# A change to a kernel

A Trainium2 kernel in raw Bass for eight cores. Each change is traced through the code before it is run; then its result is given, and at the end why.

## The inputs

From the reference program:

~~~python
kernel_name = 'mk_recurrent_d1_jaxref_1024_c9a68d'
def setup_inputs(seed: int = 0):
    np.random.seed(seed)
    _w = jnp.asarray
    def _L0_attn_setup():
        import jax, jax.numpy as jnp
        import numpy as np
        B, L, E, H, G, W, D = (2, 4096, 1024, 16, 2, 256, 64)
        def _rope(q, k, sin, cos):
            qe, qo = (q[..., ::2], q[..., 1::2])
            ke, ko = (k[..., ::2], k[..., 1::2])
            q_rot = jnp.concatenate([qe * cos - qo * sin, qe * sin + qo * cos], axis=-1)
            k_rot = jnp.concatenate([ke * cos - ko * sin, ke * sin + ko * cos], axis=-1)
            return (q_rot, k_rot)
        key = jax.random.key(seed)
        ks = jax.random.split(key, 8)
        kv_dim = E // (H // G)
        s = 0.02
        return {'x': jax.random.normal(ks[0], (B, L, E), jnp.float32), 'Wq1': jax.random.normal(ks[1], (E, E), jnp.float32) * s, 'Wq2': jax.random.normal(ks[2], (E, E), jnp.float32) * s, 'Wk1': jax.random.normal(ks[3], (E, kv_dim), jnp.float32) * s, 'Wk2': jax.random.normal(ks[4], (E, kv_dim), jnp.float32) * s, 'Wv': jax.random.normal(ks[5], (E, kv_dim), jnp.float32) * s, 'Wout': jax.random.normal(ks[6], (E, E), jnp.float32) * s, 'bout': jnp.zeros((E,), jnp.float32), 'lq1': jnp.full((D,), 0.1, jnp.float32), 'lk1': jnp.full((D,), 0.1, jnp.float32), 'lq2': jnp.full((D,), -0.1, jnp.float32), 'lk2': jnp.full((D,), -0.1, jnp.float32)}
    _L0_attn_in = _L0_attn_setup()
    def _L0_ffn_setup():
        import jax, jax.numpy as jnp
        import numpy as np
        DIM = 1024
        HIDDEN = 3072
        SCALE = 1.0 / 127.0
        def _dequant(w_int, dtype):
            return w_int.astype(dtype) * jnp.asarray(SCALE, dtype)
        key = jax.random.key(seed)
        k_x, k_g, k_u, k_d = jax.random.split(key, 4)
        x = jax.random.normal(k_x, (4, 2048, DIM), dtype=jnp.float32)
        w_gate = jax.random.randint(k_g, (HIDDEN, DIM), -127, 128, dtype=jnp.int32)
        w_up = jax.random.randint(k_u, (HIDDEN, DIM), -127, 128, dtype=jnp.int32)
        w_down = jax.random.randint(k_d, (DIM, HIDDEN), -127, 128, dtype=jnp.int32)
        return {'x': x, 'w_gate': w_gate, 'w_up': w_up, 'w_down': w_down}
    _L0_ffn_in = _L0_ffn_setup()
    _d = {
        "L0_attn_x": _L0_attn_in["x"],
        "L0_attn_Wq1": _L0_attn_in["Wq1"],
        "L0_attn_Wq2": _L0_attn_in["Wq2"],
        "L0_attn_Wk1": _L0_attn_in["Wk1"],
        "L0_attn_Wk2": _L0_attn_in["Wk2"],
        "L0_attn_Wv": _L0_attn_in["Wv"],
        "L0_attn_Wout": _L0_attn_in["Wout"],
        "L0_attn_bout": _L0_attn_in["bout"],
        "L0_attn_lq1": _L0_attn_in["lq1"],
        "L0_attn_lk1": _L0_attn_in["lk1"],
        "L0_attn_lq2": _L0_attn_in["lq2"],
        "L0_attn_lk2": _L0_attn_in["lk2"],
        "L0_ffn_w_gate": _L0_ffn_in["w_gate"],
        "L0_ffn_w_up": _L0_ffn_in["w_up"],
        "L0_ffn_w_down": _L0_ffn_in["w_down"],
    }
    _x0 = _d["L0_attn_x"]
    _d["L0_attn_x"] = jax.random.normal(jax.random.fold_in(jax.random.key(seed), 1), (2, 16384, 1024), dtype=_x0.dtype)
    del _x0
    return _d
~~~

## The kernel

This version passes the check below. Parts that the changes do not touch are left out, as marked.

~~~python
import numpy as np
from contextlib import ExitStack
import concourse.bass as bass
import concourse.mybir as mybir
from concourse.bass_utils import run_bass_kernel_spmd
F32 = mybir.dt.float32
BF16 = mybir.dt.bfloat16
I32 = mybir.dt.int32
AF = mybir.ActivationFunctionType
ALU = mybir.AluOpType
AX = mybir.AxisListType
B, L, E, H, G, W, D = 2, 16384, 1024, 16, 2, 256, 64
HID = 3072
# ... lines 14 to 16 left out
AW = 2176
ACH = AW // 128
TGRP = 512
NGRP = QPC // TGRP
EPS = 1e-5
# ... lines 22 to 32 stand in the diff
NT = 2 * NW
# ... lines 34 to 51 left out
    t, half = divmod(j, 2)
# ... lines 53 to 63 left out
def build_nc():
# ... lines 65 to 70 left out
    wq_f = ap("wq_f", [NPS * 128, 2048], F32, "ExternalInput")
    wout = ap("wout", [E, E], F32, "ExternalInput")
    bout = ap("bout", [1, E], F32, "ExternalInput")
    lvec = ap("lvec", [1, 256], F32, "ExternalInput")
    wgu_i = ap("wgu_i", [24 * 128, 2048], I32, "ExternalInput")
    wd_i = ap("wd_i", [HID, E], I32, "ExternalInput")
    tcos = ap("tcos", [128, AW], F32, "ExternalInput")
    tsin = ap("tsin", [128, AW], F32, "ExternalInput")
    iden = ap("iden", [128, 128], F32, "ExternalInput")
    out = ap("out", [QPC, E], F32, "ExternalOutput")
    scr_gu = ap("scr_gu", [24 * 128, 2048], BF16, "Internal")
    scr_b = ap("scr_b", [3, E], BF16, "Internal")
    scr_q = ap("scr_q", [ACH, 128, 2, 1024], BF16, "Internal")
    with ExitStack() as ctx:
        sb = lambda n, s, d: ctx.enter_context(nc.sbuf_tensor(n, s, d))
        mksem = lambda n: ctx.enter_context(nc.semaphore(n))
        ident_sb = sb("ident_sb", [128, 128], BF16)
        zbias = sb("zbias", [128, 1], F32)
        epsb = sb("epsb", [128, 1], F32)
# ... lines 90 to 108 stand in the diff
        s_lb = mksem("s_lb")
        s_le = mksem("s_le")
        s_lc = mksem("s_lc")
        s_bo = mksem("s_bo")
# ... lines 113 to 119 stand in the diff
        s_amv = mksem("s_amv")
# ... lines 121 to 125 left out
        s_axv = mksem("s_axv")
        s_pj = mksem("s_pj")
        s_r1 = mksem("s_r1")
        s_r2 = mksem("s_r2")
        s_q1 = mksem("s_q1")
# ... lines 131 to 153 stand in the diff
            rstd = sb1("rstd", [128, NCK], F32)
            abias = sb1("abias", [128, NCK], F32)
            lv_sb = sb1("lv_sb", [1, 256], F32)
            dots = sb1("dots", [1, 130], F32)
            bo_sb = sb1("bo_sb", [128, 8], F32)
            bsp = [sb1(f"bsp{i}", [128, 8], BF16) for i in range(3)]
# ... lines 160 to 165 left out
            def chunk_src(i):
                if i < ACH:
# ... lines 168 to 191 stand in the diff
                    e.dma_start(out=ident_sb[:], in_=iden).then_inc(s_iden, 16)
                    def rsqrt(i):
                        e.wait_ge(s_amv, i + 1)
                        e.tensor_tensor(ve[:, i:i + 1], mvb[:, i, 1:2], epsb[:], ALU.add).then_inc(s_ave, 1)
                        e.wait_ge(s_ave, i + 1)
# ... lines 197 to 203 stand in the diff
                    e.wait_ge(s_bs, 1)
                    e.tensor_tensor(brem[0][:], bo_sb[:], bsp[0][:], ALU.subtract).then_inc(s_bs, 1)
                    e.wait_ge(s_bs, 2)
                    e.tensor_copy(bsp[1][:], brem[0][:]).then_inc(s_bs, 1)
                    e.wait_ge(s_bs, 3)
# ... lines 209 to 233 stand in the diff
                        if i >= 4:
                            e.wait_ge(s_axe, i - 3)
                        e.dma_start(out=xa_f32[i % 4][:], in_=chunk_src(i)).then_inc(s_xa[i % 4], 16)
# ... lines 237 to 251 stand in the diff
                            for i in range(4):
# ... lines 253 to 312 stand in the diff
                        e.wait_ge(s_axe, i + 1)
                        if i >= 2:
                            e.wait_ge(s_axv, i - 1)
                        for k in range(8):
                            ins = e.transpose(ps_x[i % 2][:, k, :], xa_tm[i % 2][:, k * 128:(k + 1) * 128],
                                              ident_sb[:])
                            if k == 7:
                                ins.then_inc(s_axt, 1)
# ... lines 321 to 327 stand in the diff
                        for half, ps in ((0, ps_e), (1, ps_o)):
                            for k in range(8):
                                w = wk_sb[:, k, half * 128:half * 128 + 128] if p == 0 else \
                                    wq_sb[:, p - 1, k, half * 128:half * 128 + 128]
                                ins = e.matmul(ps[pp % 2][:, 0:tn], w, xna_fm[tb % 2][:, k, 0:tn],
                                               start=(k == 0), stop=(k == 7))
                                if half == 1 and k == 7:
# ... lines 335 to 341 stand in the diff
                        for j in range(nj):
                            for k in range(8):
                                ins = e.matmul(ps_v[:, j * 128:(j + 1) * 128],
                                               xna_fm[tb % 2][:, k, j * 128:(j + 1) * 128], wv_sb[:, k, :],
                                               start=(k == 0), stop=(k == 7))
# ... lines 347 to 362 stand in the diff
                                     start=True, stop=True).then_inc(s_lb, 1)
                @blk.vector
                def _(e):
                    def stats(i):
                        buf = xa_f32[i % 4]
                        e.wait_ge(s_xa[i % 4], 16 * (i // 4 + 1))
                        e.bn_stats(bnb[:, i % 2, 0:6], buf[:, 0:512])
                        e.bn_stats(bnb[:, i % 2, 6:12], buf[:, 512:1024]).then_inc(s_ast, 1)
                        e.wait_ge(s_ast, i + 1)
                        e.bn_aggr(mvb[:, i, :], bnb[:, i % 2, :]).then_inc(s_amv, 1)
                    def shift(i):
                        e.wait_ge(s_ars, i + 1)
                        e.scalar_tensor_tensor(abias[:, i:i + 1], mvb[:, i, 0:1], -1.0, rstd[:, i:i + 1],
                                               ALU.mult, ALU.mult).then_inc(s_abi, 1)
                    def rope(tb, p):
# ... lines 378 to 388 stand in the diff
                        if pp >= 1:
                            e.wait_ge(s_q2, pp)
                        e.tensor_tensor(rt[2][:, 0:tn], pe, sn, ALU.mult)
                        e.tensor_tensor(rt[3][:, 0:tn], po, cs, ALU.mult).then_inc(s_r2, 1)
                    e.memset(zbias[:], 0.0)
                    e.memset(epsb[:], EPS)
                    e.memset(mhalf[:], -0.5)
# ... lines 396 to 421 stand in the diff
                            e.wait_ge(s_lc, 1)
                            e.tensor_scalar(lamt[:, 5:6], lamt[:, 4:5], 0.8, None, ALU.add).then_inc(s_lc, 1)
# ... lines 424 to 427 left out
                            for i in range(4):
                                ins = e.tensor_scalar(lamc[:, 2 * i + 1:2 * i + 2], lamt[:, 6:7], -1.0, None,
                                                      ALU.mult)
                                if i == 3:
                                    ins.then_inc(s_lamc, 1)
                @blk.scalar
                def _(e):
                    def normalise(i):
                        e.wait_ge(s_xa[i % 4], 16 * (i // 4 + 1))
                        e.wait_ge(s_abi, i + 1)
                        if i >= 2:
                            e.wait_ge(s_axt, i - 1)
                        e.activation(xa_tm[i % 2][:], xa_f32[i % 4][:], AF.Identity,
                                     bias=abias[:, i:i + 1], scale=rstd[:, i:i + 1]).then_inc(s_axe, 1)
                    def evict_x(i):
                        e.wait_ge(s_axt, i + 1)
                        e.activation(chunk_dst(i), ps_x[i % 2][:], AF.Identity,
                                     bias=zbias[:], scale=1.0).then_inc(s_axv, 1)
                    def convert(t):
                        e.wait_ge(s_ci[t % 3], 16 * (t // 3 + 1))
                        src = cin[t % 3][:]
# ... lines 449 to 502 stand in the diff
        s_st = mksem("s_st")
# ... lines 504 to 515 left out
        s_s = mksem("s_s")
# ... lines 517 to 529 left out
        with ExitStack() as c2:
            sb2 = lambda n, s, d: c2.enter_context(nc.sbuf_tensor(n, s, d))
# ... lines 532 to 538 stand in the diff
            mvb2 = sb2("mvb2", [128, 2], F32)
            ve2 = sb2("ve2", [128, 1], F32)
            rstd2 = sb2("rstd2", [128, 1], F32)
            abias2 = sb2("abias2", [128, 1], F32)
            tnh = [sb2(f"tnh{i}", [128, TGRP], F32) for i in range(2)]
# ... lines 544 to 550 stand in the diff
            rl = sb2("rl", [128, 4, 8], F32)
            p_sb = [sb2(f"p_sb{i}", [128, 2, 2, 256], BF16) for i in range(4)]
# ... lines 553 to 564 left out
                return (dd // 8) * 56 + 48 + dd % 8
# ... lines 566 to 577 stand in the diff
                        e.wait_ge(s_ve, c + 1)
                        if c >= 1:
                            e.wait_ge(s_xe, c)
# ... lines 581 to 586 stand in the diff
                        i = 4 * (u % 2)
                        p4 = p_sb[u % 4][:].rearrange("p h b k -> p (h b) k")
                        e.tensor_tensor(p4, p4, rl[:, (u // 2) % 4, i:i + 4].unsqueeze(2).to_broadcast([128, 4, 256]),
                                        ALU.mult).then_inc(s_sc, 1)
                    def add_x(j):
                        t, half = divmod(j, 2)
                        e.wait_ge(s_pr, j + 1)
                        e.wait_ge(s_xw[t % 3], 16 * (t // 3 + 1))
                        w = xw[t % 3][:, half * 512:(half + 1) * 512]
# ... lines 596 to 601 stand in the diff
                            signs((s - 2) // 2)
                            scale(s - 2)
# ... lines 604 to 607 left out
                def _(e):
                    def load_tile(i):
# ... lines 610 to 622 stand in the diff
                        e.dma_start(out=xw[t % 3][:],
                                    in_=x_ffn[t * 128:(t + 1) * 128, :]).then_inc(s_xw[t % 3], 16)
                    def store(t):
# ... lines 626 to 637 stand in the diff
                        if s % 16 == 10 and 2 <= (s + 22) // 16 < ACH:
                            load_q((s + 22) // 16)
# ... lines 640 to 651 left out
                def _(e):
                    def scores(u):
# ... lines 654 to 661 stand in the diff
                            for h in range(2):
# ... lines 663 to 667 left out
                                if p == 1 and h == 1:
                                    ins.then_inc(s_s, 1)
# ... lines 670 to 680 left out
                    def gate(i):
# ... lines 682 to 684 left out
                        e.wait_ge(s_w[i % 3], 16 * (i // 3 + 1))
# ... lines 686 to 699 left out
                    def down(dd, part):
                        grp, r = divmod(dd, 8)
                        tt, half = divmod(r, 2)
# ... lines 703 to 709 stand in the diff
# ... lines 710 to 718 left out
                    def transposes(u):
                        v = u // 2
                        e.wait_ge(s_A, u + 1)
                        if u % 2 == 0 and v >= 1:
                            e.wait_ge(s_Te, v)
                        for h in range(2):
                            for kb in range(2):
                                ins = e.transpose(ps_t[:, kb, h, u % 2, :],
                                                  d_sb[u % 4][:, h, kb * 128:(kb + 1) * 128], ident_sb[:])
                                if h == 1 and kb == 1:
                                    ins.then_inc(s_T, 1)
# ... lines 730 to 734 left out
                    def values(qd):
                        n = qd // 4
                        e.wait_ge(s_Te, 2 * qd + 2)
                        for kb in range(2):
                            for g in range(2):
                                ins = e.matmul(ps_m[64 * g:64 * g + 64, :],
                                               v_tm[:, n + kb, 64 * g:64 * g + 64],
                                               dT_sb[qd % 2][:, kb, g, :, :].rearrange("p a b -> p (a b)"),
                                               start=(kb == 0), stop=(kb == 1))
                                if kb == 1 and g == 1:
                                    ins.then_inc(s_av, 1)
                    def project_out(j):
                        t, half = divmod(j, 2)
# ... lines 748 to 753 stand in the diff
                            ins = e.matmul(ps_m[:], a_sb[t % 3][:, k, :],
                                           wout_sb[:, k, half * 512:(half + 1) * 512],
# ... lines 756 to 789 left out
                def _(e):
                    def maxima(u):
                        e.wait_ge(s_s, u + 1)
                        for h in range(2):
                            e.tensor_reduce(negm[:, u % 4, 2 * h:2 * h + 2], ps_s[(2 * u + h) % 3][:],
                                            AX.X, ALU.max, negate=True).then_inc(s_mx, 1)
# ... lines 796 to 800 left out
                    def combine(u):
# ... lines 802 to 804 left out
                        e.tensor_tensor(d_sb[u % 4][:], p_sb[u % 4][:, :, 0, :], p_sb[u % 4][:, :, 1, :],
                                        ALU.add).then_inc(s_A, 1)
# ... lines 807 to 814 left out
                    def gate_out(j):
# ... lines 816 to 819 left out
                        e.scalar_tensor_tensor(g, ps_m[:], C_DOWN, g, ALU.mult, ALU.mult).then_inc(s_pr, 1)
                    def evict_x(c):
                        e.wait_ge(s_xt, c + 1)
                        e.tensor_copy(xn_fm[(c // 4 + 1) % 2][:, :, (c % 4) * 128:(c % 4 + 1) * 128],
                                      ps_mx).then_inc(s_xv, 1)
                    def gate_in(s):
                        e.wait_ge(s_th, s + 1)
                        if is_m(s):
# ... lines 828 to 830 left out
                            e.scalar_tensor_tensor(u_sb[i % 2][:], tnh[s % 2][:], 1.0, ps_f[gate_use(i) % 3][:],
                                                   ALU.add, ALU.mult).then_inc(s_u, 1)
                        else:
# ... lines 834 to 837 left out
                            e.scalar_tensor_tensor(g_sb[t % 3][:, half * 512:(half + 1) * 512], tnh[s % 2][:], 1.0,
                                                   ps_f[down_use(dd) % 3][:], ALU.add, ALU.mult).then_inc(s_u, 1)
# ... lines 840 to 844 left out
                    def stats(c):
                        e.wait_ge(s_x, 16 * (c + 1))
                        e.bn_stats(bnb2[:, 0:6], xc[:, 0:512])
                        e.bn_stats(bnb2[:, 6:12], xc[:, 512:1024]).then_inc(s_st, 1)
# ... lines 849 to 940 left out
    wq_f = np.concatenate([_k_major(w, even(range(4 * s, 4 * s + 4)) + odd(range(4 * s, 4 * s + 4)))
                           for w in (wq1, wq2) for s in range(4)], axis=0)
# ... lines 943 to 973 left out
~~~

## The check

Each version is built for the chip and then run in the instruction-level simulator with its race detector on. The run must end, and the outputs must be finite and agree with the reference within bounds. A version can fail by a data race, a semaphore race, a deadlock, NaN or inf, wrong values, a read of memory that it has not written, or a refusal by the build. The simulator fills memory that was never written with NaN and refuses most reads of bytes that still belong to an earlier tile.

## Change 1, to the kernel above

~~~diff
--- before.py
+++ after.py
@@ -22,11 +22,24 @@
 INV127 = 1.0 / 127.0
 C_GATE = 0.5 * INV127
 C_DOWN = 0.25 * INV127 ** 3
-TB = [(0, 512), (512, 512), (1024, 512), (1536, 512), (2048, 128)]
+TB = [(0, 128), (128, 512), (640, 512), (1152, 512), (1664, 512)]
 NTB = len(TB)
 NCK = ACH + 4
 NPS = 8
-NCV = 2 + NPS + 24
+NPP = 9 * NTB
+NG1 = 20
+NCV = 2 + NPS + NG1
+WV_T = 1 + NPS
+def chunk_slot(i):
+    return 9 * ((i - 1) // 4) + 2 * ((i - 1) % 4) + 1
+def conv_slot(t):
+    return t - 1 if t <= WV_T else 9 + (9 * (t - WV_T - 1)) // 5
+STATS_AT = {chunk_slot(i) - 5: i for i in range(1, NCK) if chunk_slot(i) >= 5}
+SHIFT_AT = {p + 1: i for p, i in STATS_AT.items()}
+XT_AT = {chunk_slot(i): i for i in range(1, NCK)}
+LOADX_AT = {max(chunk_slot(i) - 9, 0) if i > 4 else -1: i for i in range(4, NCK)}
+CONV_AT = {conv_slot(t): t for t in range(1, NCV)}
+assert len(CONV_AT) == NCV - 1 and max(CONV_AT) < NPP
 SPG = 32
 NST = SPG * NGRP
 NU = NST
@@ -90,19 +103,22 @@
         mhalf = sb("mhalf", [128, 1], F32)
         ones1 = sb("ones1", [1, 128], F32)
         ones3 = sb("ones3", [3, 128], BF16)
-        bias3 = sb("bias3", [3, E], BF16)
         lamt = sb("lamt", [128, 8], F32)
         lamc = sb("lamc", [128, 8], F32)
         k_sb = [sb(f"k_sb{i}", [128, AW], BF16) for i in range(2)]
         v_tm = sb("v_tm", [128, ACH, 128], BF16)
-        xn_fm = [sb(f"xn_fm{i}", [128, 8, TGRP], BF16) for i in range(2)]
+        xn_fm = [sb("xn_fm0", [128, 8, TGRP], BF16)]
+        wgut = [sb(f"wgut{i}", [128, 16, 128], BF16) for i in range(2)]
+        q_sb = [sb(f"q_sb{i}", [128, 2, 2, 4, 128], BF16) for i in range(2)]
         s_const = mksem("s_const")
         s_iden = mksem("s_iden")
         s_lamc = mksem("s_lamc")
         s_kc = mksem("s_kc")
         s_b3 = mksem("s_b3")
-        s_cs = [mksem(f"s_cs{i}") for i in range(2)]
-        s_qs = mksem("s_qs")
+        s_cs = [mksem(f"s_cs{i}") for i in range(3)]
+        s_qs = [mksem(f"s_qs{i}") for i in range(NTB)]
+        s_w = [mksem(f"s_w{i}") for i in range(3)]
+        s_qb = [mksem(f"s_qb{i}") for i in range(2)]
         s_lv = mksem("s_lv")
         s_lm = mksem("s_lm")
         s_lr = mksem("s_lr")
@@ -113,7 +129,7 @@
         s_bs = mksem("s_bs")
         s_bw = mksem("s_bw")
         s_xa = [mksem(f"s_xa{i}") for i in range(4)]
-        s_tab = [mksem(f"s_tab{i}") for i in range(2)]
+        s_tab = [mksem(f"s_tab{i}") for i in range(NTB)]
         s_ci = [mksem(f"s_ci{i}") for i in range(3)]
         s_cvt = mksem("s_cvt")
         s_ast = mksem("s_ast")
@@ -131,23 +147,22 @@
         s_q2 = mksem("s_q2")
         s_pv = mksem("s_pv")
         s_vv = mksem("s_vv")
-        NPP = NTB * 9
         with ExitStack() as c1:
             sb1 = lambda n, s, d: c1.enter_context(nc.sbuf_tensor(n, s, d))
             ps1 = lambda n, s, d: c1.enter_context(nc.psum_tensor(n, s, d))
+            rst = [[sb1(f"rst{i}{h}", [128, 4, NPS, 128], BF16) for h in range(2)] for i in range(2)]
+            kst = [sb1(f"kst{h}", [128, AW], BF16) for h in range(2)]
             wk_sb = sb1("wk_sb", [128, 8, 256], BF16)
             wv_sb = sb1("wv_sb", [128, 8, 128], BF16)
             wq_sb = sb1("wq_sb", [128, NPS, 8, 256], BF16)
-            cos_sb = sb1("cos_sb", [128, AW], F32)
-            sin_sb = sb1("sin_sb", [128, AW], F32)
+            cos_sb = [sb1(f"cos_sb{i}", [128, 512], F32) for i in range(2)]
+            sin_sb = [sb1(f"sin_sb{i}", [128, 512], F32) for i in range(2)]
             xa_f32 = [sb1(f"xa_f32_{i}", [128, E], F32) for i in range(4)]
             xa_tm = [sb1(f"xa_tm{i}", [128, E], BF16) for i in range(2)]
             xna_fm = [sb1(f"xna_fm{i}", [128, 8, 512], BF16) for i in range(2)]
             cin = [sb1(f"cin{i}", [128, 2048], I32) for i in range(3)]
-            cout = [sb1(f"cout{i}", [128, 2048], BF16) for i in range(2)]
+            cout = [sb1(f"cout{i}", [128, 2048], BF16) for i in range(3)]
             rt = [sb1(f"rt{i}", [128, 512], F32) for i in range(4)]
-            rst = [[sb1(f"rst{i}{h}", [128, 4, NPS, 128], BF16) for h in range(2)] for i in range(2)]
-            kst = [sb1(f"kst{h}", [128, AW], BF16) for h in range(2)]
             bnb = sb1("bnb", [128, 2, 12], F32)
             mvb = sb1("mvb", [128, NCK, 2], F32)
             ve = sb1("ve", [128, NCK], F32)
@@ -168,24 +183,20 @@
                     return x_attn[i * 128:(i + 1) * 128, :]
                 return x_ffn[(i - ACH) * 128:(i - ACH + 1) * 128, :]
             def chunk_dst(i):
+                j = (i - 1) % 4
+                if i == 0:
+                    return xna_fm[0][:, :, 0:128]
                 if i < ACH:
-                    return xna_fm[(i // 4) % 2][:, :, (i % 4) * 128:(i % 4 + 1) * 128]
-                return xn_fm[0][:, :, (i - ACH) * 128:(i - ACH + 1) * 128]
-            def chunks_of(tb):
-                return range(4 + 4 * tb, min(8 + 4 * tb, NCK))
+                    return xna_fm[((i - 1) // 4 + 1) % 2][:, :, j * 128:j * 128 + 128]
+                return xn_fm[0][:, :, j * 128:j * 128 + 128]
             def conv_src(t):
                 if t == 0:
                     return wk_f[:, :].bitcast(I32)
-                if t == 1:
+                if t < WV_T:
+                    return wq_f[(t - 1) * 128:t * 128, :].bitcast(I32)
+                if t == WV_T:
                     return wv_f[:, :].bitcast(I32)
-                if t < 2 + NPS:
-                    return wq_f[(t - 2) * 128:(t - 1) * 128, :].bitcast(I32)
-                return wgu_i[(t - 2 - NPS) * 128:(t - 1 - NPS) * 128, :]
-            def tiles_of(tb, p):
-                lo = {1: 0, 2: 8, 3: 16}.get(tb)
-                if lo is None or p < 1:
-                    return []
-                return [2 + NPS + lo + p - 1]
+                return wgu_i[(t - 10) * 128:(t - 9) * 128, :]
             with nc.Block("proj") as blk:
                 @blk.gpsimd
                 def _(e):
@@ -197,7 +208,7 @@
                         e.tensor_tensor(rstd[:, i:i + 1], ve[:, i:i + 1], mhalf[:],
                                         ALU.pow).then_inc(s_ars, 1)
                     e.wait_ge(s_const, 1)
-                    for i in range(4):
+                    for i in range(3):
                         rsqrt(i)
                     e.wait_ge(s_bo, 16)
                     e.tensor_copy(bsp[0][:], bo_sb[:]).then_inc(s_bs, 1)
@@ -209,25 +220,24 @@
                     e.tensor_tensor(brem[1][:], brem[0][:], bsp[1][:], ALU.subtract).then_inc(s_bs, 1)
                     e.wait_ge(s_bs, 4)
                     e.tensor_copy(bsp[2][:], brem[1][:]).then_inc(s_bs, 1)
-                    for tb, (t0, tn) in enumerate(TB):
-                        for p in range(9):
-                            pp = 9 * tb + p
-                            if p >= 1 and p % 2 == 0 and 4 + 4 * tb + p // 2 - 1 in chunks_of(tb):
-                                rsqrt(4 + 4 * tb + p // 2 - 1)
-                            if p == 0:
-                                d1, d2 = kst[0][:, t0:t0 + tn], kst[1][:, t0:t0 + tn]
-                                s1, s2 = rt, rt
-                                cut = lambda a: a[:, 0:tn]
-                            else:
-                                d1 = rst[tb % 2][0][:, 0:tn // 128, p - 1, :]
-                                d2 = rst[tb % 2][1][:, 0:tn // 128, p - 1, :]
-                                cut = lambda a: a[:, 0:tn].rearrange("p (j t) -> p j t", t=128)
-                                if p == 1 and tb >= 2:
-                                    e.wait_ge(s_qs, 16 * 8 * (tb - 1))
-                            e.wait_ge(s_r1, pp + 1)
-                            e.tensor_tensor(d1, cut(rt[0]), cut(rt[1]), ALU.subtract).then_inc(s_q1, 1)
-                            e.wait_ge(s_r2, pp + 1)
-                            e.tensor_tensor(d2, cut(rt[2]), cut(rt[3]), ALU.add).then_inc(s_q2, 1)
+                    for pp in range(NPP):
+                        tb, p = divmod(pp, 9)
+                        t0, tn = TB[tb]
+                        if pp in STATS_AT:
+                            rsqrt(STATS_AT[pp])
+                        if p == 0:
+                            d1, d2 = kst[0][:, t0:t0 + tn], kst[1][:, t0:t0 + tn]
+                            cut = lambda a: a[:, 0:tn]
+                        else:
+                            d1 = rst[tb % 2][0][:, 0:tn // 128, p - 1, :]
+                            d2 = rst[tb % 2][1][:, 0:tn // 128, p - 1, :]
+                            cut = lambda a: a[:, 0:tn].rearrange("p (j t) -> p j t", t=128)
+                            if p == 1 and tb >= 2:
+                                e.wait_ge(s_qs[tb - 2], 16 * 8)
+                        e.wait_ge(s_r1, pp + 1)
+                        e.tensor_tensor(d1, cut(rt[0]), cut(rt[1]), ALU.subtract).then_inc(s_q1, 1)
+                        e.wait_ge(s_r2, pp + 1)
+                        e.tensor_tensor(d2, cut(rt[2]), cut(rt[3]), ALU.add).then_inc(s_q2, 1)
                 @blk.sync
                 def _(e):
                     def load_x(i):
@@ -237,15 +247,21 @@
                     def load_w(t):
                         if t >= 3:
                             e.wait_ge(s_cvt, t - 2)
-                        n = 1024 if t == 1 else 2048
+                        n = 1024 if t == WV_T else 2048
                         e.dma_start(out=cin[t % 3][:, 0:n], in_=conv_src(t)).then_inc(s_ci[t % 3], 16)
                     def store_w(t):
-                        m = t - 2 - NPS
+                        m = t - WV_T - 1
                         e.wait_ge(s_cvt, t + 1)
                         e.dma_start(out=scr_gu[m * 128:(m + 1) * 128, :],
-                                    in_=cout[m % 2][:]).then_inc(s_cs[m % 2], 16)
+                                    in_=cout[m % 3][:]).then_inc(s_cs[m % 3], 16)
+                    def load_tab(tb):
+                        t0, tn = TB[tb]
+                        if tb >= 2:
+                            e.wait_ge(s_r2, 9 * (tb - 1))
+                        e.dma_start(out=cos_sb[tb % 2][:, 0:tn], in_=tcos[:, t0:t0 + tn]).then_inc(s_tab[tb], 16)
+                        e.dma_start(out=sin_sb[tb % 2][:, 0:tn], in_=tsin[:, t0:t0 + tn]).then_inc(s_tab[tb], 16)
                     def store_q(tb):
-                        n = TB[tb][1] // 128
+                        b0, n = TB[tb][0] // 128, TB[tb][1] // 128
                         e.wait_ge(s_q1, 9 * tb + 9)
                         e.wait_ge(s_q2, 9 * tb + 9)
                         for half in range(2):
@@ -253,60 +269,59 @@
                                 ii, hh = divmod(i, 2)
                                 r0 = hh * 64 + half * 32
                                 e.dma_start(
-                                    out=scr_q[4 * tb:4 * tb + n, r0:r0 + 32, ii, :].rearrange("j r x -> r j x"),
+                                    out=scr_q[b0:b0 + n, r0:r0 + 32, ii, :].rearrange("j r x -> r j x"),
                                     in_=rst[tb % 2][half][32 * i:32 * i + 32, 0:n].rearrange(
-                                        "r j a t -> r j (a t)")).then_inc(s_qs, 16)
+                                        "r j a t -> r j (a t)")).then_inc(s_qs[tb], 16)
+                    load_x(0)
+                    load_w(0)
+                    load_tab(0)
+                    load_x(1)
+                    load_w(1)
+                    load_x(2)
+                    load_w(2)
                     e.dma_start(out=lv_sb[:], in_=lvec).then_inc(s_lv, 16)
-                    load_x(0)
-                    load_x(1)
-                    load_w(0)
-                    load_x(2)
-                    load_w(1)
+                    e.dma_start(out=bo_sb[:], in_=bout.rearrange("o (p n) -> (o p) n", p=128)).then_inc(s_bo, 16)
                     load_x(3)
-                    load_w(2)
-                    e.dma_start(out=cos_sb[:, 0:512], in_=tcos[:, 0:512]).then_inc(s_tab[0], 16)
-                    e.dma_start(out=sin_sb[:, 0:512], in_=tsin[:, 0:512]).then_inc(s_tab[0], 16)
-                    e.dma_start(out=bo_sb[:], in_=bout.rearrange("o (p n) -> (o p) n", p=128)).then_inc(s_bo, 16)
+                    load_x(LOADX_AT[-1])
                     load_w(3)
-                    load_w(4)
-                    load_w(5)
-                    e.dma_start(out=cos_sb[:, 512:AW], in_=tcos[:, 512:AW]).then_inc(s_tab[1], 16)
-                    e.dma_start(out=sin_sb[:, 512:AW], in_=tsin[:, 512:AW]).then_inc(s_tab[1], 16)
-                    for tb in range(NTB):
-                        for p in range(9):
-                            if p % 2 == 0 and p < 8 and 4 + 4 * tb + p // 2 in chunks_of(tb):
-                                load_x(4 + 4 * tb + p // 2)
-                            if tb == 0 and p + 6 < 2 + NPS:
-                                load_w(p + 6)
-                            if tb == 0 and p >= 6:
-                                load_w(2 + NPS + p - 6)
-                            for t in tiles_of(tb, p):
-                                if t + 3 < NCV:
-                                    load_w(t + 3)
+                    for pp in range(NPP):
+                        if pp in CONV_AT:
+                            t = CONV_AT[pp]
+                            if t + 3 < NCV:
+                                load_w(t + 3)
+                            if t > WV_T:
                                 store_w(t)
-                            if p == 3 and tb >= 1:
-                                store_q(tb - 1)
-                            if p == 3 and tb == NTB - 1:
-                                e.wait_ge(s_bs, 5)
-                                for i in range(3):
-                                    e.dma_start(out=scr_b[i].rearrange("(p n) -> p n", p=128),
-                                                in_=bsp[i][:]).then_inc(s_bw, 16)
-                                e.wait_ge(s_q1, 9 * tb + 1)
-                                e.wait_ge(s_q2, 9 * tb + 1)
-                                for half in range(2):
-                                    for i in range(4):
-                                        br, g = divmod(i, 2)
-                                        r0 = g * 64 + half * 32
-                                        e.dma_start(out=k_sb[br][r0:r0 + 32, :],
-                                                    in_=kst[half][32 * i:32 * i + 32, :]).then_inc(s_kc, 16)
+                        if pp in LOADX_AT:
+                            load_x(LOADX_AT[pp])
+                        if pp % 9 == 3 and pp // 9 + 1 < NTB:
+                            load_tab(pp // 9 + 1)
+                        if pp == 7:
+                            e.wait_ge(s_bs, 5)
+                            for i in range(3):
+                                e.dma_start(out=scr_b[i].rearrange("(p n) -> p n", p=128),
+                                            in_=bsp[i][:]).then_inc(s_bw, 16)
+                        if pp % 9 == 4 and pp >= 9:
+                            store_q(pp // 9 - 1)
+                        if pp == 9 * (NTB - 1) + 5:
+                            e.wait_ge(s_q1, 9 * (NTB - 1) + 1)
+                            e.wait_ge(s_q2, 9 * (NTB - 1) + 1)
+                            for half in range(2):
+                                for i in range(4):
+                                    br, g = divmod(i, 2)
+                                    r0 = g * 64 + half * 32
+                                    e.dma_start(out=k_sb[br][r0:r0 + 32, :],
+                                                in_=kst[half][32 * i:32 * i + 32, :]).then_inc(s_kc, 16)
+                            for i in range(2):
+                                e.wait_ge(s_cs[i], 16)
+                                e.dma_start(out=wgut[i][:].rearrange("p k n -> p (k n)"),
+                                            in_=scr_gu[i * 128:(i + 1) * 128, :]).then_inc(s_w[i], 16)
+                            for b in range(2):
+                                e.wait_ge(s_qs[b], 16 * 8)
+                                e.dma_start(out=q_sb[b][:].rearrange("p i b s t -> p i (b s t)"),
+                                            in_=scr_q[b]).then_inc(s_qb[b], 16)
                     store_q(NTB - 1)
-                    e.wait_ge(s_bw, 16 * 3)
-                    e.dma_start(out=bias3[:], in_=scr_b).then_inc(s_b3, 16)
-                    e.wait_ge(s_qs, 16 * 8 * NTB)
-                    e.wait_ge(s_kc, 16 * 8)
-                    e.wait_ge(s_b3, 16)
-                    e.wait_ge(s_cs[0], 16 * 12)
-                    e.wait_ge(s_cs[1], 16 * 12)
+                    for i in range(3):
+                        e.wait_ge(s_cs[i], 16 * ((NG1 - 1 - i) // 3 + 1))
                 @blk.tensor
                 def _(e):
                     def transposes(i):
@@ -321,7 +336,8 @@
                     def pair(tb, p):
                         pp = 9 * tb + p
                         tn = TB[tb][1]
-                        e.wait_ge(s_cvt, 1 if p == 0 else p + 2)
+                        if tb == 0:
+                            e.wait_ge(s_cvt, p + 1)
                         if pp >= 2:
                             e.wait_ge(s_r1, pp - 1)
                             e.wait_ge(s_r2, pp - 1)
@@ -335,7 +351,7 @@
                                     ins.then_inc(s_pj, 1)
                     def values(tb):
                         if tb == 0:
-                            e.wait_ge(s_cvt, 2)
+                            e.wait_ge(s_cvt, WV_T + 1)
                         else:
                             e.wait_ge(s_vv, tb)
                         nj = TB[tb][1] // 128
@@ -347,16 +363,14 @@
                                 if j == nj - 1 and k == 7:
                                     ins.then_inc(s_pv, 1)
                     e.wait_ge(s_iden, 16)
-                    for i in range(4):
-                        transposes(i)
+                    transposes(0)
                     for tb in range(NTB):
-                        e.wait_ge(s_axv, min(4 * tb + 4, ACH))
+                        e.wait_ge(s_axv, 4 * tb + 1)
                         for p in range(9):
                             pair(tb, p)
-                            if p == 0:
-                                values(tb)
-                            if p >= 2 and p % 2 == 0 and 4 + 4 * tb + p // 2 - 1 in chunks_of(tb):
-                                transposes(4 + 4 * tb + p // 2 - 1)
+                            if 9 * tb + p in XT_AT:
+                                transposes(XT_AT[9 * tb + p])
+                        values(tb)
                         if tb == 0:
                             e.wait_ge(s_lr, 1)
                             e.matmul(ps_lam[:], ones1[:], dots[:, 128:130],
@@ -378,11 +392,11 @@
                         pp = 9 * tb + p
                         t0, tn = TB[tb]
                         e.wait_ge(s_pj, pp + 1)
-                        if p == 0 and tb < 2:
+                        if p == 0:
                             e.wait_ge(s_tab[tb], 16 * 2)
                         if pp >= 1:
                             e.wait_ge(s_q1, pp)
-                        cs, sn = cos_sb[:, t0:t0 + tn], sin_sb[:, t0:t0 + tn]
+                        cs, sn = cos_sb[tb % 2][:, 0:tn], sin_sb[tb % 2][:, 0:tn]
                         pe, po = ps_e[pp % 2][:, 0:tn], ps_o[pp % 2][:, 0:tn]
                         e.tensor_tensor(rt[0][:, 0:tn], pe, cs, ALU.mult)
                         e.tensor_tensor(rt[1][:, 0:tn], po, sn, ALU.mult).then_inc(s_r1, 1)
@@ -396,26 +410,25 @@
                     e.memset(ones3[:], 1.0)
                     e.memset(lamc[:], 1.0)
                     e.memset(ones1[:], 1.0).then_inc(s_const, 1)
-                    for i in range(4):
+                    for i in range(3):
                         stats(i)
-                        if i >= 1:
-                            shift(i - 1)
-                    shift(3)
-                    e.wait_ge(s_lv, 16)
-                    e.tensor_tensor(dots[:, 0:64], lv_sb[:, 0:64], lv_sb[:, 64:128], ALU.mult)
-                    e.tensor_tensor(dots[:, 64:128], lv_sb[:, 128:192], lv_sb[:, 192:256],
-                                    ALU.mult).then_inc(s_lm, 1)
-                    e.wait_ge(s_lm, 1)
-                    e.tensor_reduce(dots[:, 128:129], dots[:, 0:64], AX.X, ALU.add)
-                    e.tensor_reduce(dots[:, 129:130], dots[:, 64:128], AX.X, ALU.add).then_inc(s_lr, 1)
-                    for tb in range(NTB):
-                        for p in range(9):
-                            if p % 2 == 1 and 4 + 4 * tb + p // 2 in chunks_of(tb):
-                                stats(4 + 4 * tb + p // 2)
-                            rope(tb, p)
-                            if p >= 1 and p % 2 == 0 and 4 + 4 * tb + p // 2 - 1 in chunks_of(tb):
-                                shift(4 + 4 * tb + p // 2 - 1)
-                        if tb == 1:
+                        shift(i)
+                    for pp in range(NPP):
+                        tb, p = divmod(pp, 9)
+                        if pp in STATS_AT:
+                            stats(STATS_AT[pp])
+                        if pp in SHIFT_AT:
+                            shift(SHIFT_AT[pp])
+                        rope(tb, p)
+                        if pp == 2:
+                            e.wait_ge(s_lv, 16)
+                            e.tensor_tensor(dots[:, 0:64], lv_sb[:, 0:64], lv_sb[:, 64:128], ALU.mult)
+                            e.tensor_tensor(dots[:, 64:128], lv_sb[:, 128:192], lv_sb[:, 192:256],
+                                            ALU.mult).then_inc(s_lm, 1)
+                            e.wait_ge(s_lm, 1)
+                            e.tensor_reduce(dots[:, 128:129], dots[:, 0:64], AX.X, ALU.add)
+                            e.tensor_reduce(dots[:, 129:130], dots[:, 64:128], AX.X, ALU.add).then_inc(s_lr, 1)
+                        if pp == 18:
                             e.wait_ge(s_le, 1)
                             e.tensor_tensor(lamt[:, 4:5], lamt[:, 2:3], lamt[:, 3:4],
                                             ALU.subtract).then_inc(s_lc, 1)
@@ -449,54 +462,47 @@
                         if t == 0:
                             e.activation(wk_sb[:].rearrange("p k n -> p (k n)"), src.bitcast(F32), AF.Identity,
                                          bias=zbias[:], scale=0.125).then_inc(s_cvt, 1)
-                        elif t == 1:
+                        elif t < WV_T:
+                            e.activation(wq_sb[:, t - 1].rearrange("p k n -> p (k n)"), src.bitcast(F32),
+                                         AF.Identity, bias=zbias[:], scale=1.0).then_inc(s_cvt, 1)
+                        elif t == WV_T:
                             e.activation(wv_sb[:].rearrange("p k n -> p (k n)"), src.bitcast(F32)[:, 0:1024],
                                          AF.Identity, bias=zbias[:], scale=1.0).then_inc(s_cvt, 1)
-                        elif t < 2 + NPS:
-                            e.activation(wq_sb[:, t - 2].rearrange("p k n -> p (k n)"), src.bitcast(F32),
-                                         AF.Identity, bias=zbias[:], scale=1.0).then_inc(s_cvt, 1)
                         else:
-                            m = t - 2 - NPS
-                            if m >= 2:
-                                e.wait_ge(s_cs[m % 2], 16 * (m // 2))
-                            e.activation(cout[m % 2][:], src, AF.Identity,
+                            m = t - WV_T - 1
+                            if m >= 3:
+                                e.wait_ge(s_cs[m % 3], 16 * (m // 3))
+                            e.activation(cout[m % 3][:], src, AF.Identity,
                                          bias=zbias[:], scale=1.0).then_inc(s_cvt, 1)
                     def evict_v(tb):
-                        n = TB[tb][1] // 128
+                        b0, n = TB[tb][0] // 128, TB[tb][1] // 128
                         e.wait_ge(s_pv, tb + 1)
-                        e.activation(v_tm[:, 4 * tb:4 * tb + n, :].rearrange("p j d -> p (j d)"),
+                        e.activation(v_tm[:, b0:b0 + n, :].rearrange("p j d -> p (j d)"),
                                      ps_v[:, 0:n * 128], AF.Identity, bias=zbias[:], scale=1.0).then_inc(s_vv, 1)
                     e.wait_ge(s_const, 1)
-                    for i in range(4):
+                    normalise(0)
+                    evict_x(0)
+                    convert(0)
+                    for i in (1, 2):
                         normalise(i)
-                        if i >= 1:
-                            evict_x(i - 1)
-                        if i >= 2:
-                            convert(i - 2)
-                    evict_x(3)
-                    convert(2)
-                    for tb in range(NTB):
-                        for p in range(9):
-                            if tb == 0 and p < 7:
-                                convert(3 + p)
-                            if p == 1:
-                                evict_v(tb)
-                            if p >= 3 and p % 2 == 1 and 4 + 4 * tb + p // 2 - 1 in chunks_of(tb):
-                                evict_x(4 + 4 * tb + p // 2 - 1)
-                            for t in tiles_of(tb, p):
-                                convert(t)
-                            if p >= 1 and p % 2 == 0 and 4 + 4 * tb + p // 2 - 1 in chunks_of(tb):
-                                normalise(4 + 4 * tb + p // 2 - 1)
-                        if 4 + 4 * tb + 3 in chunks_of(tb):
-                            evict_x(4 + 4 * tb + 3)
-                        if tb == 0:
+                    for pp in range(NPP):
+                        tb, p = divmod(pp, 9)
+                        if pp in CONV_AT:
+                            convert(CONV_AT[pp])
+                        if pp in SHIFT_AT:
+                            normalise(SHIFT_AT[pp])
+                        if pp - 1 in XT_AT:
+                            evict_x(XT_AT[pp - 1])
+                        if p == 1 and tb >= 1:
+                            evict_v(tb - 1)
+                        if pp == 11:
                             e.wait_ge(s_lb, 1)
                             e.activation(lamt[:, 2:4], ps_lam[:], AF.Exp,
                                          bias=zbias[:], scale=1.0).then_inc(s_le, 1)
+                    evict_v(NTB - 1)
         s_wd = mksem("s_wd")
+        s_cv = [mksem(f"s_cv{i}") for i in range(24 - NG1)]
         s_wo = mksem("s_wo")
-        s_w = [mksem(f"s_w{i}") for i in range(3)]
-        s_q = [mksem(f"s_qb{i}") for i in range(2)]
         s_x = mksem("s_x")
         s_xw = [mksem(f"s_xw{i}") for i in range(3)]
         s_out = [mksem(f"s_out{i}") for i in range(3)]
@@ -532,7 +538,9 @@
             ps2 = lambda n, s, d: c2.enter_context(nc.psum_tensor(n, s, d))
             wdT = sb2("wdT", [128, 24, E], BF16)
             wout_sb = sb2("wout_sb", [128, 8, E], BF16)
-            wgut = [sb2(f"wgut{i}", [128, 16, 128], BF16) for i in range(3)]
+            xn_fm.append(sb2("xn_fm1", [128, 8, TGRP], BF16))
+            wgut.append(sb2("wgut2", [128, 16, 128], BF16))
+            bias3 = sb2("bias3", [3, E], BF16)
             xc = sb2("xc", [128, E], F32)
             xn_tm = sb2("xn_tm", [128, E], BF16)
             bnb2 = sb2("bnb2", [128, 12], F32)
@@ -544,7 +552,6 @@
             u_sb = [sb2(f"u_sb{i}", [128, TGRP], BF16) for i in range(2)]
             h_sb = sb2("h_sb", [128, 24, TGRP], BF16)
             g_sb = [sb2(f"g_sb{i}", [128, E], F32) for i in range(3)]
-            q_sb = [sb2(f"q_sb{i}", [128, 2, 2, 4, 128], BF16) for i in range(2)]
             negm = sb2("negm", [128, 4, 4], F32)
             zs = sb2("zs", [128, 4, 8], F32)
             rz = sb2("rz", [128, 4, 8], F32)
@@ -566,12 +573,8 @@
             with nc.Block("main") as blk:
                 @blk.gpsimd
                 def _(e):
-                    for i in range(4):
-                        e.dma_start(out=wdT[:, 6 * i:6 * i + 6, :],
-                                    in_=wd_i[768 * i:768 * i + 768, :].rearrange("(k p) n -> p k n", p=128)
-                                    ).then_inc(s_wd, 16)
-                    e.dma_start(out=wout_sb[:],
-                                in_=wout.rearrange("(k p) n -> p k n", p=128)).then_inc(s_wo, 16)
+                    e.wait_ge(s_qs[NTB - 1], 16 * 8)
+                    e.wait_ge(s_kc, 16 * 8)
                     def rsqrt(c):
                         e.wait_ge(s_mv, c + 1)
                         e.tensor_tensor(ve2[:], mvb2[:, 1:2], epsb[:], ALU.add).then_inc(s_ve, 1)
@@ -581,6 +584,8 @@
                         e.tensor_tensor(rstd2[:], ve2[:], mhalf[:], ALU.pow).then_inc(s_rd, 1)
                     def signs(v):
                         e.wait_ge(s_rz, v + 1)
+                        if v == 0:
+                            e.wait_ge(s_lamc, 1)
                         e.tensor_tensor(rl[:, v % 4, :], rz[:, v % 4, :], lamc[:], ALU.mult).then_inc(s_rl, 1)
                     def scale(u):
                         e.wait_ge(s_rl, u // 2 + 1)
@@ -596,6 +601,15 @@
                         e.tensor_tensor(w, w, g_sb[t % 3][:, half * 512:(half + 1) * 512],
                                         ALU.add).then_inc(s_os, 1)
                     for s in range(NEND):
+                        if s < 2 * (24 - NG1) and s % 2 == 0:
+                            m = NG1 + s // 2
+                            e.dma_start(out=scr_gu[m * 128:(m + 1) * 128, :],
+                                        in_=wgu_i[m * 128:(m + 1) * 128, :]).then_inc(s_cv[m - NG1], 16)
+                        if s < 24:
+                            e.dma_start(out=wdT[:, s, :], in_=wd_i[128 * s:128 * s + 128, :]).then_inc(s_wd, 16)
+                        if s == 24:
+                            e.dma_start(out=wout_sb[:],
+                                        in_=wout.rearrange("(k p) n -> p k n", p=128)).then_inc(s_wo, 16)
                         if s - 3 in LN_AT:
                             rsqrt(LN_AT[s - 3])
                         if s % 2 == 0 and 2 <= s < NU + 2:
@@ -610,13 +624,14 @@
                         if i >= 3:
                             e.wait_ge(s_up, i - 2)
                         m = i % 24
+                        if i < 24 and m >= NG1:
+                            e.wait_ge(s_cv[m - NG1], 16)
                         e.dma_start(out=wgut[i % 3][:].rearrange("p k n -> p (k n)"),
                                     in_=scr_gu[m * 128:(m + 1) * 128, :]).then_inc(s_w[i % 3], 16)
                     def load_q(b):
-                        if b >= 2:
-                            e.wait_ge(s_s, 16 * (b - 2) + 8)
+                        e.wait_ge(s_s, 16 * (b - 2) + 8)
                         e.dma_start(out=q_sb[b % 2][:].rearrange("p i b s t -> p i (b s t)"),
-                                    in_=scr_q[b]).then_inc(s_q[b % 2], 16)
+                                    in_=scr_q[b]).then_inc(s_qb[b % 2], 16)
                     def load_xw(t):
                         if t >= 3:
                             e.wait_ge(s_out[t % 3], 16 * (t // 3))
@@ -626,12 +641,12 @@
                         e.wait_ge(s_os, 2 * t + 2)
                         e.dma_start(out=out[t * 128:(t + 1) * 128, :],
                                     in_=xw[t % 3][:]).then_inc(s_out[t % 3], 16)
-                    load_tile(0)
-                    load_q(0)
-                    load_q(1)
-                    load_tile(1)
+                    for tb in range(NTB):
+                        e.wait_ge(s_qs[tb], 16 * 8)
                     for t in range(3):
                         load_xw(t)
+                    e.wait_ge(s_bw, 16 * 3)
+                    e.dma_start(out=bias3[:], in_=scr_b).then_inc(s_b3, 16)
                     for s in range(NEND):
                         if is_m(s) and m_index(s) + 2 < 24 * NGRP:
                             load_tile(m_index(s) + 2)
@@ -654,8 +669,10 @@
                         t, c = divmod(u, 8)
                         n, qt = divmod(t, 2)
                         b = n + qt
+                        if u == 0:
+                            e.wait_ge(s_kc, 16 * 8)
                         if c == 0 and (t == 0 or qt == 1):
-                            e.wait_ge(s_q[b % 2], 16 * (b // 2 + 1))
+                            e.wait_ge(s_qb[b % 2], 16 * (b // 2 + 1))
                         if u >= 1:
                             e.wait_ge(s_p, 2 * u - 1)
                         for p in range(2):
@@ -703,7 +720,7 @@
                         if part == 0:
                             bank_free(down_use(dd))
                             if dd == 0:
-                                e.wait_ge(s_wd, 16 * 4)
+                                e.wait_ge(s_wd, 16 * 24)
                             if r == 0:
                                 e.wait_ge(s_h, 24 * grp + 12)
                         elif r == 0:
@@ -748,6 +765,7 @@
                         e.wait_ge(s_ae, 2 * t + 2)
                         if j == 0:
                             e.wait_ge(s_wo, 16)
+                            e.wait_ge(s_b3, 16)
                         e.matmul(ps_m[:], ones3[:], bias3[:, half * 512:(half + 1) * 512],
                                  start=True, stop=False)
                         for k in range(8):
~~~

### Trace

1. Inventory, in diff order.
- Constants: TB becomes 128 then four of 512. New slot maps; NCV = 2+8+20 = 30; WV_T = 9.
- Persistent buffers: bias3 and xn_fm[1] leave; wgut[0..1] and q_sb enter. Semaphores s_cs[3], s_qs[5], s_w, s_qb, s_tab[5].
- c1: rst and kst move first, cos/sin become two 512-wide slots, cout has three.
- chunk_dst, conv_src: new index maps.
- proj gpsimd: flat pp loop, per-block s_qs waits. proj sync: new load order, load_tab, early wgut and q loads, fewer final waits.
- proj tensor: one chunk up front, values at block end. proj vector and scalar: flat loops, lambda at pp 2, 11 and 18.
- main: xn_fm[1], wgut[2], bias3 allocated in c2; gpsimd spreads wdT over 24 steps, casts four tiles in DRAM, loads wout at s = 24; sync waits s_qs, s_bw, s_cv; tensor waits s_kc, s_qb, s_wd 384, s_b3.

2. Maps by hand. chunk_slot: i=1..4 give 1,3,5,7; i=5..8 give 10,12,14,16; i=20 gives 43. STATS_AT: chunk 3 at 0, 4 at 2, 5 at 5, 6 at 7, 20 at 38. Chunks 0..2 are done before the loop, so all 21 are covered. LOADX_AT: 4 at -1, 5 at 1, 6 at 3, 8 at 7, 9 at 10. conv_slot: t=1..9 give 0..8; t=10 gives 9, 11 gives 10, 12 gives 12, 13 gives 14, 29 gives 43. All distinct, 29 keys, below NPP = 45; the assert holds.

3. Space, in bytes per partition, small tensors rounded to 32. Persistent: small ones 1184, k_sb 8704, v_tm 4352, xn_fm 8192, wgut 8192, q_sb 8192, giving 38816. c1: rst 32768, kst 8704, wk 4096, wv 2048, wq 32768, cos and sin 8192, xa_f32 16384, xa_tm 4096, xna_fm 16384, cin 24576, cout 12288, rt 8192, giving 170496; small ones, with two brem of 32 bytes assumed from hidden lines, about 2336. Total about 211648. The SBUF page of the Trainium skill gives 224 minus 16 KiB, 212992, so about 1.3 KB remains. The growth over the previous version is only 1024. In c2 the 6144 lost by moving buffers equals the 6144 gained in persistent space. It fits, narrowly.

4. Does the start deadlock? Scalar runs normalise(0), then evict_x(0) waits s_axt 1; tensor's `transposes(0)` needs s_axe 1. Then convert(0), normalise(1), normalise(2) (s_axt 1). Sync's load_x(4) needs s_axe 1, met. Tensor pair(0,0) needs s_cvt 1 and s_axv 1. Scalar pp 1: convert(2), then normalise(3) needs s_axt 2 from transposes(1) at tensor pp 1, which needs s_cvt 2 and s_axe 2. Scalar pp 3: convert(4), normalise(4) needs s_axt 3, given at tensor pp 3. Scalar pp 6: convert(7), normalise(5) needs s_axt 4, given at pp 5. Tensor pair(0,8) needs s_cvt 9 (scalar pp 7), values(0) needs 10 (scalar pp 8). Block 1 needs s_axv 5: evict_x(4) at scalar pp 8. No cycle.

5. Later trips. Vector shift at pp needs gpsimd's rsqrt at pp-1, which needs ropes only up to pp-2. evict_v(0) at pp 10 needs s_pv 1; values(1) at pp 17 needs s_vv 1. Lambda: s_lr from vector pp 2, s_lb after block 0, s_le at scalar pp 11, used at vector pp 18. Last trip: tb 4 needs s_axv 17, evict_x(16) at scalar pp 35, and tensor starts pp 36. evict_v(4) follows the loop. All advance.

6. Is xna_fm overwritten under a reader? Chunks 1..4 go to slot 1 and block 1 reads slot 1; 5..8 go to slot 0 for block 2. evict_x(5) waits for transposes(5) at tensor pp 10, after values(0), and PE matmuls complete in order. Chunks 17..20 land in xn_fm[0]. Block 0 reads 128 columns of slot 0, written by chunk 0. The order holds at `e.wait_ge(s_axt, i + 1)`.

7. Tables. load_tab(2) at pp 12 waits s_r2 9, so ropes 0..8 have finished with slot 0. load_tab(4) at pp 30 waits 27. Each block has its own semaphore and waits 32. PSUM pairs still wait s_r1 and s_r2 at pp-1.

8. Shared DMA counters. s_cs[0] serves m=0,3,...,18. convert of m=3 waits 16, so store 3 cannot be in flight with store 0; the wgut wait of 16 is met only by store 0. Final waits 7, 7 and 6 times 16 match m = 0..19. s_ci loads wait for the convert three back. s_w and s_qb each have one load in flight: load_tile starts at 2 in main, and load_q(2) waits s_s 8, past the use of block 0.

9. scr_q. Store 0 is issued at pp 13, store 1 at 22, store 3 at 40. The q loads at pp 41 wait s_qs[0] and s_qs[1] at 128, which cover blocks 0 and 1..4. gpsimd's rewrite of rst at tb 2, 3, 4 waits s_qs[0], [1], [2]. kst columns 0..2175 are complete at s_q1, s_q2 37.

10. Unfinished DMAs crossing into main. Store 4 reads rst[0], store 3 reads rst[1], the k copies read kst. wdT (49152 bytes) lies over all 41472 of them. gpsimd waits s_qs[4] and s_kc, but not s_qs[3]. Is the rst[1] rewrite ordered? rst[1] sits at bytes 16384..32767, so wdT steps s = 8..15 write it. By then gpsimd has done signs(2), which needs s_rz 3 and so scores(5). Sync waits all s_qs before load_tile(2), and tensor's gate(2) waits s_w[2]. `(dd // 8) * 56 + 48` suggests 24 gates come first in a group, putting gate(2) near slot 2, before scores(5). The path exists, though the slot function is among hidden lines.

11. bsp is read by DMAs not awaited in proj. It lies near c1 byte 172600; the c2 tensors inferred from visible uses end near 168500. `e.wait_ge(s_bw, 16 * 3)` guards the scr_b read. The remaining c2 declarations are hidden, so a small doubt stays.

12. down(0) wants s_wd 384; the 24th load is issued at gpsimd s = 23, needing scores only up to 22. Downs follow 24 gates, slot 24 onward. project_out(0) wants s_wo, issued at s = 24. Would it come too early? Its result is multiplied by g_sb, filled by downs from slot 24, while three g_sb slots must be recycled by slot 30; that places it around 25 to 30. Its slot is hidden, but the wait appears reachable. s_cv: tile 20 is cast at s = 0 and read much later; int32 to bf16 casts are issued from gpsimd, as the DMA page demands.

13. Operands and names. wdT rows 128s+p match the former (k p) order. bias3 is filled under s_b3 before project_out(0). v_tm and scr_q use b0 = TB/128, so absolute positions agree. lamc is awaited at v = 0, k_sb at u = 0.

14. Weighing. No certain fault was found. The riskiest access is wdT over rst[1], closed by sync's `e.wait_ge(s_qs[tb], 16 * 8)` ahead of the tile loads that tensor awaits; next come the narrow space and the hidden project_out slot. The forecast is a pass.

Verdict before the run: it passes the check (chance of passing: 82 in 100).

### Result

The version passed the check. It also gave the right result on a Trainium2 chip.

## Why change 1 passed

A near version deadlocked:

~~~text
DeadlockException: Deadlock detected!
simulate(): machine quiescent with 5 timeline(s) still parked — deadlock:
  Core 0: ACT waits for SP, SP waits for ACT.
  Core 0: ACT is stuck at I-2244 (EventSemaphore, just before kernel.py:452): s_xa0 (Sem127) is 16 and must be >= 32. SP I-364 (DMACopy, kernel.py:246) would add 16, but comes 11 instructions after I-353, where SP is stuck; 3 more instructions would add to it.
  Core 0: SP is stuck at I-353 (EventSemaphore, just before kernel.py:251): s_cvt (Sem139) is 5 and must be >= 6. ACT I-2249 (Activation, kernel.py:465) would add 1, but comes 5 instructions after I-2244, where ACT is stuck; 24 more instructions would add to it.
[cut]
~~~

From that version to this one:

~~~diff
--- before.py
+++ after.py
@@ -38,5 +38,5 @@
 SHIFT_AT = {p + 1: i for p, i in STATS_AT.items()}
 XT_AT = {chunk_slot(i): i for i in range(1, NCK)}
-LOADX_AT = {chunk_slot(i) - 9: i for i in range(1, NCK) if chunk_slot(i) >= 9}
+LOADX_AT = {max(chunk_slot(i) - 9, 0) if i > 4 else -1: i for i in range(4, NCK)}
 CONV_AT = {conv_slot(t): t for t in range(1, NCV)}
 assert len(CONV_AT) == NCV - 1 and max(CONV_AT) < NPP
@@ -283,4 +283,5 @@
                     e.dma_start(out=bo_sb[:], in_=bout.rearrange("o (p n) -> (o p) n", p=128)).then_inc(s_bo, 16)
                     load_x(3)
+                    load_x(LOADX_AT[-1])
                     load_w(3)
                     for pp in range(NPP):
~~~

The likeliest break is coverage: each of the 21 chunks must be loaded before ACT needs it, and SP must not be held by a wait that ACT meets only later. The start loads chunks 0 to 3, `LOADX_AT` keys 0 and up give 5 to 20, and `load_x(LOADX_AT[-1])` gives chunk 4. It waits only for `s_axe` 1, which `normalise(0)` supplies.

The near version kept only chunks with `chunk_slot(i) >= 9`. Chunk 4 has slot 7, so nothing loaded it. ACT at pp 3 finished `convert(4)`, making `s_cvt` 5, and parked in `normalise(4)`, which needs `s_xa[0]` at 32; only chunk 0 had added 16. SP at pp 4 parked in `load_w(8)`, which needs `s_cvt` 6, given by `convert(5)` behind ACT's stop. I-364, which the message says would add 16, is likely `load_x(8)` at pp 7: the right count but the wrong chunk.

The deciding rule comes from the code and the message: a queue parked on a wait issues nothing behind it, so the awaited increment must stand ahead of any wait that depends on what the parked engine issues behind its stop.

The trace in hindsight. Steps 2 and 4 decided it: "LOADX_AT: 4 at -1" and "Sync's load_x(4) needs s_axe 1, met". Recounted: maps, 211648 bytes, about 1,200 left, `s_cs` counts 7, 7, 6, store slots 13, 22, 40. Step 4 did not walk SP's `load_w` waits inside the loop, where the near version also parked. Steps 10 and 12 rested on the left-out slot functions, steps 3 and 11 on sizes of undeclared or hidden tensors. The pass settles that the build found space and that the checker saw no race over `rst`, `bsp` or `wdT` and no stall at `s_wd`, `s_wo` or `s_b3`. The chip run shows a right result there, not the absence of a rare race.

To carry over. When a prefetch schedule becomes a map filtered by slot number, list every index that the prologue and the map together load, and check that each load is issued ahead of any wait for an increment that the engine that consumes it makes only behind its own wait for that load.
